# Attention weighted-values stage: hi/lo value halves stacked on 128 partitions, with the probability split, semaphore counts and SBUF overlays reworked to match

A Trainium2 kernel in raw Bass, reviewed for correctness before it was run.

## The reference

~~~python
import numpy as np
import jax
import jax.numpy as jnp
def _softmax(x, axis=-1):
    return jax.nn.softmax(x, axis=axis)
def _gelu(x):
    return jax.nn.gelu(x, approximate=True)
def _silu(x):
    return jax.nn.silu(x)
def _sigmoid(x):
    return jax.nn.sigmoid(x)
def _layernorm(x, axis=-1, eps=1e-05):
    m = jnp.mean(x, axis=axis, keepdims=True)
    v = jnp.var(x, axis=axis, keepdims=True)
    return (x - m) / jnp.sqrt(v + eps)
def _scatter_add(tgt, idx, src, axis=0):
    return tgt.at[idx].add(src)
def _segment_sum(src, seg, n):
    return jax.ops.segment_sum(src, seg, n)
kernel_name = 'mk_flamingo_gated_d1_seqx_r8_9073a9'
def setup_inputs(seed: int=0):
    np.random.seed(seed)
    _w = jnp.asarray
    def _rec_inputs():
        import jax
        import jax.numpy as jnp
        _rk = jax.random.key(seed)
        x = 7.22e-05 + 1 * jax.random.normal(jax.random.fold_in(_rk, 1), (32, 64, 512), jnp.float32)
        _lenS = 64 - jax.random.randint(jax.random.fold_in(_rk, 7), (32,), 0, max(1, 64 // 4) + 1, jnp.int32)
        _lenS2 = 64 - jax.random.randint(jax.random.fold_in(_rk, 8), (32,), 0, max(1, 64 // 4) + 1, jnp.int32)
        _ctx_4096P = jax.random.normal(jax.random.fold_in(_rk, 11), (32, 16, 512), jnp.float32)
        _ctx_4096c = jax.random.dirichlet(jax.random.fold_in(_rk, 511), 0.3 * jnp.ones((16,), jnp.float32), (32, 64))
        _ctx_4096t = jnp.einsum('bsk,bkd->bsd', _ctx_4096c, _ctx_4096P)
        _ctx_4096t = _ctx_4096t * jax.lax.rsqrt(jnp.mean(jnp.square(_ctx_4096t)) + 1e-12) * 0.953939
        ctx_4096 = 4.13588e-05 + 0.999923 * (_ctx_4096t + 0.3 * jax.random.normal(jax.random.fold_in(_rk, 611), (32, 64, 512), jnp.float32))
        _g = jax.random.normal(jax.random.fold_in(_rk, 9001), (2, 1), jnp.float32)
        _g = jnp.sign(_g) * jnp.maximum(jnp.abs(_g), 1.0) + (_g == 0) * 1.0
        g_xattn = _g[0]
        g_ffn = _g[1]
        return (x, ctx_4096, g_xattn, g_ffn)
    x, ctx_4096, g_xattn, g_ffn = _rec_inputs()
    def _L0_xattn_setup():
        import jax, jax.numpy as jnp
        import numpy as np
        B, S, D = (1, 256, 512)
        H, HKV, DK, DV = (32, 8, 128, 128)
        key = jax.random.key(seed)
        ks = jax.random.split(key, 7)
        std = 0.02
        return {'q': jax.random.normal(ks[0], (B, S, D), jnp.float32), 'k': jax.random.normal(ks[1], (B, S, D), jnp.float32), 'v': jax.random.normal(ks[2], (B, S, D), jnp.float32), 'Wq': jax.random.normal(ks[3], (H * DK, D), jnp.float32) * std, 'Wk': jax.random.normal(ks[4], (HKV * DK, D), jnp.float32) * std, 'Wv': jax.random.normal(ks[5], (HKV * DV, D), jnp.float32) * std, 'Wd': jax.random.normal(ks[6], (D, H * DV), jnp.float32) * std}
    _L0_xattn_all = _L0_xattn_setup()
    _L0_xattn_in = {k: v for k, v in _L0_xattn_all.items() if k in ('Wq', 'Wk', 'Wv', 'Wd')}
    del _L0_xattn_all
    def _L0_ffn_setup():
        import jax, jax.numpy as jnp
        import numpy as np
        B, S, H, I, R = (4, 32, 512, 1792, 4)
        def _anemll_linear(x, w, su, sv):
            w_eff = w * (su @ sv)
            return jnp.einsum('bsh,oh->bso', x, w_eff)
        key = jax.random.key(seed)
        ks = jax.random.split(key, 10)
        sd = 0.02
        return {'x': jax.random.normal(ks[0], (B, S, H), dtype=jnp.float32), 'gate_w': jax.random.normal(ks[1], (I, H), dtype=jnp.float32) * sd, 'gate_su': jax.random.normal(ks[2], (I, R), dtype=jnp.float32) * 0.5, 'gate_sv': jax.random.normal(ks[3], (R, H), dtype=jnp.float32) * 0.5, 'up_w': jax.random.normal(ks[4], (I, H), dtype=jnp.float32) * sd, 'up_su': jax.random.normal(ks[5], (I, R), dtype=jnp.float32) * 0.5, 'up_sv': jax.random.normal(ks[6], (R, H), dtype=jnp.float32) * 0.5, 'down_w': jax.random.normal(ks[7], (H, I), dtype=jnp.float32) * sd, 'down_su': jax.random.normal(ks[8], (H, R), dtype=jnp.float32) * 0.5, 'down_sv': jax.random.normal(ks[9], (R, I), dtype=jnp.float32) * 0.5}
    _L0_ffn_all = _L0_ffn_setup()
    _L0_ffn_in = {k: v for k, v in _L0_ffn_all.items() if k in ('gate_w', 'gate_su', 'gate_sv', 'up_w', 'up_su', 'up_sv', 'down_w', 'down_su', 'down_sv')}
    del _L0_ffn_all
    return {'x': x, 'ctx_4096': ctx_4096, 'g_xattn': g_xattn, 'g_ffn': g_ffn, 'L0_xattn_Wq': _L0_xattn_in['Wq'], 'L0_xattn_Wk': _L0_xattn_in['Wk'], 'L0_xattn_Wv': _L0_xattn_in['Wv'], 'L0_xattn_Wd': _L0_xattn_in['Wd'], 'L0_ffn_gate_w': _L0_ffn_in['gate_w'], 'L0_ffn_gate_su': _L0_ffn_in['gate_su'], 'L0_ffn_gate_sv': _L0_ffn_in['gate_sv'], 'L0_ffn_up_w': _L0_ffn_in['up_w'], 'L0_ffn_up_su': _L0_ffn_in['up_su'], 'L0_ffn_up_sv': _L0_ffn_in['up_sv'], 'L0_ffn_down_w': _L0_ffn_in['down_w'], 'L0_ffn_down_su': _L0_ffn_in['down_su'], 'L0_ffn_down_sv': _L0_ffn_in['down_sv']}
def reference(x, ctx_4096, g_xattn, g_ffn, L0_xattn_Wq, L0_xattn_Wk, L0_xattn_Wv, L0_xattn_Wd, L0_ffn_gate_w, L0_ffn_gate_su, L0_ffn_gate_sv, L0_ffn_up_w, L0_ffn_up_su, L0_ffn_up_sv, L0_ffn_down_w, L0_ffn_down_su, L0_ffn_down_sv):
    import jax
    import jax.numpy as jnp
    def _L0_xattn_ref(q, k, v, Wq, Wk, Wv, Wd):
        import jax, jax.numpy as jnp
        import numpy as np
        B, S, D = (1, 256, 512)
        H, HKV, DK, DV = (32, 8, 128, 128)
        b, s, _ = q.shape
        exp = H // HKV
        Q = (q @ Wq.T).reshape(b, s, HKV, exp, DK)
        K = (k @ Wk.T).reshape(b, s, HKV, DK)
        V = (v @ Wv.T).reshape(b, s, HKV, DV)
        scale = DK ** (-0.5)
        scores = jnp.einsum('bqhed,bkhd->bheqk', Q, K) * scale
        causal = jnp.tril(jnp.ones((s, s), dtype=bool))
        scores = jnp.where(causal, scores, jnp.finfo(scores.dtype).min)
        probs = jax.nn.softmax(scores, axis=-1)
        attn = jnp.einsum('bheqk,bkhd->bqhed', probs, V)
        attn = attn.reshape(b, s, H * DV)
        return attn @ Wd.T
    def _L0_ffn_ref(x, gate_w, gate_su, gate_sv, up_w, up_su, up_sv, down_w, down_su, down_sv):
        import jax, jax.numpy as jnp
        import numpy as np
        B, S, H, I, R = (4, 32, 512, 1792, 4)
        def _anemll_linear(x, w, su, sv):
            w_eff = w * (su @ sv)
            return jnp.einsum('bsh,oh->bso', x, w_eff)
        a = _anemll_linear(x, gate_w, gate_su, gate_sv)
        b = _anemll_linear(x, up_w, up_su, up_sv)
        d = jax.nn.silu(a) * b
        return _anemll_linear(d, down_w, down_su, down_sv)
    x = x + jnp.tanh(g_xattn[0]) * _L0_xattn_ref(_layernorm(x, axis=-1), ctx_4096, ctx_4096, L0_xattn_Wq, L0_xattn_Wk, L0_xattn_Wv, L0_xattn_Wd)
    x = x + jnp.tanh(g_ffn[0]) * _L0_ffn_ref(_layernorm(x, axis=-1), L0_ffn_gate_w, L0_ffn_gate_su, L0_ffn_gate_sv, L0_ffn_up_w, L0_ffn_up_su, L0_ffn_up_sv, L0_ffn_down_w, L0_ffn_down_su, L0_ffn_down_sv)
    return x
_drawn_inputs = setup_inputs
def setup_inputs(seed=0):
    import zlib
    import numpy as np
    out = dict(_drawn_inputs(seed))
    spreads = {}
    factors = {}
    for name, (base, spread) in spreads.items():
        noise = np.random.default_rng([zlib.crc32(name.encode()), seed]).standard_normal(out[name].shape)
        drawn = base * np.exp(spread * noise) if base else spread * noise
        out[name] = jnp.asarray(drawn.astype(out[name].dtype))
    for name, factor in factors.items():
        out[name] = (out[name] * factor).astype(out[name].dtype)
    return out
~~~

## The kernel before

This version passed the check below.

Parts that the change does not touch are left out, as marked.

~~~python
from contextlib import ExitStack
import concourse.bass as bass
from concourse import mybir
F32 = mybir.dt.float32
F32R = mybir.dt.float32r
ALU = mybir.AluOpType
ACT = mybir.ActivationFunctionType
AX = mybir.AxisListType
ds = bass.ds
P = 128
B, S, D = 32, 64, 512
T = B * S
TT = T // P
KC = D // P
HKV, G, DK = 8, 4, 128
C = 256
NCH = T // C
CB = C // S
CT = C // P
NU = HKV * NCH
NORM = NU - NCH + 3
I = 1792
NJ = I // P
NP = 3 * NJ
FC = 512
NFC = T // FC
FT = FC // P
NIG = NJ // 2
R = 4
SCALE = float(DK) ** -0.5
MASKED = -3.0e38
EPS = 1e-5
def bass_flamingo_gated_block(nc, x, ctx_t, g_xattn, g_ffn, w1, wq, wd, wf, sf_l, sf_r, out):
    with ExitStack() as es:
        def sb(name, shape, dt=F32, stack=es):
            return stack.enter_context(nc.sbuf_tensor(name, shape, dt))
        def sem(name):
            return es.enter_context(nc.semaphore(name))
        kd = nc.dram_tensor("k_scratch", [HKV, NCH, P, C], F32).ap()
        vd = nc.dram_tensor("v_scratch", [HKV, NCH, P, CT, DK], F32).ap()
        ed = nc.dram_tensor("ffn_eff_scratch", [NP, P, D], F32).ap()
# ... lines 42 to 56 left out
        X = sb("X", [P, TT, D])
        xt_hi = sb("xt_hi", [P, KC, T], F32R)
        with ExitStack() as start:
            w1_raw = sb("w1_raw", [P, 2 * KC * 2, 512], F32, start)
        xt_lo = sb("xt_lo", [P, KC, T], F32R)
        with ExitStack() as one:
            wk_hi = sb("wk_hi", [P, HKV, KC, DK], F32R, one)
            wk_lo = sb("wk_lo", [P, HKV, KC, DK], F32R, one)
            wv_hi = sb("wv_hi", [P, 2, KC, 512], F32R, one)
            wv_lo = sb("wv_lo", [P, 2, KC, 512], F32R, one)
            c_raw = sb("c_raw", [P, KC, C], F32, one)
            c_hi = [sb(f"c_hi{p}", [P, KC, C], F32R, one) for p in range(2)]
            c_lo = [sb(f"c_lo{p}", [P, KC, C], F32R, one) for p in range(2)]
            k_st = sb("k_st", [P, HKV, C], F32, one)
            v_st = sb("v_st", [P, 2, 4, CT, DK], F32, one)
        with ExitStack() as two:
            wq_hi = sb("wq_hi", [P, G, KC, DK], F32R, two)
            wq_lo = sb("wq_lo", [P, G, KC, DK], F32R, two)
            wq_raw = sb("wq_raw", [P, G, KC, DK], F32, two)
            k_sb = sb("k_sb", [P, C], F32, two)
            v_raw = sb("v_raw", [P, CT, DK], F32, two)
            q_sb = sb("q_sb", [P, CB, G, S], F32, two)
            prob = sb("prob", [P, CB * G // 2, S], F32, two)
            wd_hi = sb("wd_hi", [P, 2, G, D], F32R, two)
            wd_lo = sb("wd_lo", [P, 2, G, D], F32R, two)
            wd_raw = sb("wd_raw", [P, G, D], F32, two)
            e_raw = sb("e_raw", [P, D], F32, two)
            e_eff = sb("e_eff", [P, D], F32, two)
            el_raw = sb("el_raw", [P, P], F32, two)
            er_raw = sb("er_raw", [P, D], F32, two)
            el = sb("el", [P, P], F32R, two)
            er = sb("er", [P, D], F32R, two)
            pt_hi = sb("pt_hi", [P, CT, G * S], F32R, two)
            pt_lo = sb("pt_lo", [P, CT, G * S], F32R, two)
            v_hi = sb("v_hi", [P, CT, DK], F32R, two)
            v_lo = sb("v_lo", [P, CT, DK], F32R, two)
            o_hi = sb("o_hi", [P, G, C], F32R, two)
            o_lo = sb("o_lo", [P, G, C], F32R, two)
        with ExitStack() as three:
            d_hi = [sb(f"d_hi{t}", [P, FC], F32R, three) for t in range(2)]
            d_lo = [sb(f"d_lo{t}", [P, FC], F32R, three) for t in range(2)]
            s_sb = [sb(f"s_sb{t}", [P, FC], F32, three) for t in range(2)]
            d_sb = [sb(f"d_sb{t}", [P, FC], F32, three) for t in range(2)]
            sb("over_attention", [P, 4, D], F32, three)
            sb("over_k_v_q_prob", [P, 4, D], F32, three)
            gu_hi = [sb(f"gu_hi{t}", [P, 2, KC, P], F32R, three) for t in range(2)]
            sb("over_wd_hi1", [P, G, D], F32, three)
            gu_lo = [sb(f"gu_lo{t}", [P, 2, KC, P], F32R, three) for t in range(2)]
            sb("over_wd_lo1", [P, G, D], F32, three)
            dn_hi = [sb(f"dn_hi{t}", [P, D], F32R, three) for t in range(2)]
            dn_lo = [sb(f"dn_lo{t}", [P, D], F32R, three) for t in range(2)]
            f_raw = [sb(f"f_raw{t}", [P, 3, D], F32, three) for t in range(1)]
            sb("over_attention_2", [P, 34, P], F32, three)
            f_raw.append(sb("f_raw1", [P, 3, D], F32, three))
        bank = [es.enter_context(nc.psum_tensor(f"bank{i}", [P, 512], F32)) for i in range(8)]
        d_x = sem("d_x")
        d_g = sem("d_g")
        d_w1 = [sem(f"d_w1_{n}") for n in range(8)]
        d_c = sem("d_c")
        d_ko = [sem(f"d_ko{n}") for n in range(4)]
        d_vo = [sem(f"d_vo{n}") for n in range(2)]
        d_k, d_v, d_wq, d_wd = sem("d_k"), sem("d_v"), sem("d_wq"), sem("d_wd")
        d_e, d_eo, d_lr = sem("d_e"), sem("d_eo"), sem("d_lr")
        d_f = [sem(f"d_f{t}") for t in range(2)]
        d_out = sem("d_out")
        g_const, g_pow, g_clo = sem("g_const"), sem("g_pow"), sem("g_clo")
        g_wq, g_wd = sem("g_wq"), sem("g_wd")
        g_f = [sem(f"g_f{t}") for t in range(2)]
        v_const = sem("v_const")
        a_tanh, a_w1, a_chi, a_k, a_xt = sem("a_tanh"), sem("a_w1"), sem("a_chi"), sem("a_k"), sem("a_xt")
        v_wk, v_wvh, v_wv, v_v = sem("v_wk"), sem("v_wvh"), sem("v_wv"), sem("v_v")
        v_bn, v_ln, v_eps, v_xn, v_xt = sem("v_bn"), sem("v_ln"), sem("v_eps"), sem("v_xn"), sem("v_xt")
        p_k, p_v, p_xt = sem("p_k"), sem("p_v"), sem("p_xt")
        p_q, p_s, p_pt, p_o, p_y, p_e = sem("p_q"), sem("p_s"), sem("p_pt"), sem("p_o"), sem("p_y"), sem("p_e")
        a_q, a_exp, a_pt, a_o, a_wq, a_wd = (sem("a_q"), sem("a_exp"), sem("a_pt"), sem("a_o"), sem("a_wq"),
                                             sem("a_wd"))
        v_add, v_max, v_sub, v_sum, v_inv, v_p = (sem("v_add"), sem("v_max"), sem("v_sub"), sem("v_sum"),
                                                  sem("v_inv"), sem("v_p"))
        v_o, v_y, v_e, v_lr = sem("v_o"), sem("v_y"), sem("v_e"), sem("v_lr")
        a_v, v_vl, v_pt = sem("a_v"), sem("v_vl"), sem("v_pt")
        p_g = [sem(f"p_g{t}") for t in range(2)]
        p_d, p_yf = sem("p_d"), sem("p_yf")
# ... lines 139 to 143 left out
        def f32(ap):
            return ap.bitcast(F32)
        def three_pass(eng, to, pairs):
            terms = [t for (ah, al), (bh, bl) in pairs for t in ((ah, bh), (ah, bl), (al, bh))]
            for n, (a, b) in enumerate(terms):
                last = eng.matmul(to, a, b, start=(n == 0), stop=(n == len(terms) - 1))
            return last
        def ln_stats(v, tile, m):
            if not (isinstance(m, int) and m == 0):
                v.wait_ge(v_xn, 2 * m)
            for p in range(2):
                v.bn_stats(bn[:, p, :], X[:, ds(tile + p, 1), :].rearrange("p a d -> p (a d)")).then_inc(v_bn, 1)
            v.wait_ge(v_bn, 2 * m + 2)
            v.tensor_tensor(mean[:, :], bn[:, :, 1], bn[:, :, 4], ALU.add).then_inc(v_ln, 1)
            v.tensor_tensor(half_gap[:, :], bn[:, :, 1], bn[:, :, 4], ALU.subtract).then_inc(v_ln, 1)
            v.tensor_tensor(veps[:, :], bn[:, :, 2], bn[:, :, 5], ALU.add).then_inc(v_ln, 1)
            v.wait_ge(v_ln, 6 * m + 3)
# ... lines 161 to 169 left out
        def ln_apply(v, tile, m):
# ... lines 171 to 173 left out
            for p in range(2):
                v.tensor_scalar(xn[:, p, :], X[:, ds(tile + p, 1), :].rearrange("p a d -> p (a d)"),
                                mean[:, p:p + 1], rstd[:, p:p + 1], ALU.subtract, ALU.mult).then_inc(v_xn, 1)
        def ln_transpose(t, n, p, bk, lag):
            if not (isinstance(n, int) and n < lag):
                t.wait_ge(v_xt, n - lag + 1)
            t.wait_ge(v_xn, n + 1)
            for k in range(KC):
                last = t.transpose(bk[:, k * P:(k + 1) * P], xn[:, p, k * P:(k + 1) * P], ident[:, :])
            last.then_inc(p_xt, 1)
        def ln_hi(a, tile, n, bk):
            a.wait_ge(p_xt, n + 1)
            a.activation(xt_hi[:, :, ds(tile * P, P)], bk[:, :].rearrange("p (k t) -> p k t", k=KC),
                         ACT.Copy).then_inc(a_xt, 1)
        def ln_lo(v, tile, n, bk):
            v.wait_ge(a_xt, n + 1)
            v.tensor_tensor(xt_lo[:, :, ds(tile * P, P)], bk[:, :].rearrange("p (k t) -> p k t", k=KC),
                            f32(xt_hi[:, :, ds(tile * P, P)]), ALU.subtract).then_inc(v_xt, 1)
        block = es.enter_context(nc.Block())
        @block.sync
        def _(sp):
            def load_c(c):
                sp.wait_ge(a_chi, c)
                sp.wait_ge(g_clo, c)
                sp.dma_start(c_raw[:, :, :], ctx_t[ds(c, 1)].rearrange("a p k t -> (a p) k t")).then_inc(d_c, 16)
            def store_k(c):
                for n in range(4):
# ... lines 201 to 204 left out
            def store_v(c):
                for n in range(2):
                    sp.wait_ge(v_v, 4 * c + 2 * n + 2)
                    sp.dma_start(vd.rearrange("h c p t d -> c p h (t d)")[ds(c, 1)]
                                 .rearrange("a p h n -> (a p) h n")[:, 4 * n:4 * n + 4, :],
                                 v_st[:, n, :, :, :].rearrange("p h t d -> p h (t d)")).then_inc(d_vo[n], 16)
# ... lines 211 to 218 left out
                load_w1(n)
            load_c(2)
            store_k(0)
            for n in range(4):
                sp.dma_start(X[:, 4 * n:4 * n + 4, :], x[4 * n:4 * n + 4].rearrange("n p d -> p n d")).then_inc(d_x, 16)
            sp.dma_start(graw[:, 0:1], g_xattn[None, :].to_broadcast([P, 1])).then_inc(d_g, 16)
            sp.dma_start(graw[:, 1:2], g_ffn[None, :].to_broadcast([P, 1])).then_inc(d_g, 16)
            store_v(0)
            with sp.Fori(1, NCH - 2) as c:
                load_c(c + 2)
                store_k(c)
                store_v(c)
            store_k(NCH - 2)
            store_v(NCH - 2)
            def load_k(u):
                sp.dma_start(k_sb[:, :], kd.rearrange("h c p t -> (h c) p t")[ds(u, 1)]
                             .rearrange("a p t -> (a p) t")).then_inc(d_k, 16)
            def load_v(u):
                sp.dma_start(v_raw[:, :, :], vd.rearrange("h c p t d -> (h c) p t d")[ds(u, 1)]
                             .rearrange("a p t d -> (a p) t d")).then_inc(d_v, 16)
            def load_e(m):
                sp.dma_start(e_raw[:, :], wf[ds(m, 1)].rearrange("a p d -> (a p) d")).then_inc(d_e, 16)
            def load_lr(m):
                sp.dma_start(el_raw[:, :], sf_l[ds(m, 1)].rearrange("a p d -> (a p) d")).then_inc(d_lr, 16)
                sp.dma_start(er_raw[:, :], sf_r[ds(m, 1)].rearrange("a p d -> (a p) d")).then_inc(d_lr, 16)
            for n in range(4):
                sp.wait_ge(d_ko[n], 16 * (NCH - 1))
            for n in range(2):
                sp.wait_ge(d_vo[n], 16 * (NCH - 1))
            sp.wait_ge(p_k, 4 * NCH)
            load_k(0)
            load_v(0)
            store_k(NCH - 1)
            store_v(NCH - 1)
            sp.wait_ge(p_v, 4 * NCH)
            load_lr(0)
            load_e(0)
            def unit_dmas(i, e_now, e_next):
                sp.wait_ge(v_vl, i + 1)
                load_v(i + 1)
                sp.wait_ge(p_s, i + 1)
                load_k(i + 1)
                if e_next:
                    sp.wait_ge(v_lr, 5 * i + 5)
                    load_lr(i + 1)
                if e_now:
                    sp.wait_ge(v_e, i + 1)
                    sp.dma_start(ed[ds(i, 1)].rearrange("a p d -> (a p) d"), e_eff[:, :]).then_inc(d_eo, 16)
                if e_next:
                    load_e(i + 1)
            for n in range(4):
                sp.wait_ge(d_ko[n], 16 * NCH)
            for n in range(2):
                sp.wait_ge(d_vo[n], 16 * NCH)
            with sp.Fori(0, NP - 1) as i:
                unit_dmas(i, True, True)
            unit_dmas(NP - 1, True, False)
            def load_f(ig, t):
                sp.dma_start(f_raw[t][:, :, :], ed.rearrange("(j n) p d -> j p n d", n=3)[ds(2 * ig + t, 1)]
                             .rearrange("a p n d -> (a p) n d")).then_inc(d_f[t], 16)
            sp.wait_ge(d_eo, 16 * NP)
            for t in range(2):
                load_f(0, t)
            with sp.Fori(NP, NU - 1) as i:
                unit_dmas(i, False, False)
            with sp.Fori(1, NIG) as ig:
                for t in range(2):
                    sp.wait_ge(g_f[t], 3 * ig)
                    load_f(ig, t)
            with sp.Fori(0, NFC - 1) as c:
                sp.wait_ge(v_yf, FT * ((NIG - 1) * NFC + c + 1))
                sp.dma_start(out[ds(FT * c, FT)].rearrange("n p d -> p n d"),
                             X[:, ds(FT * c, FT), :]).then_inc(d_out, 16)
            for n in range(TT - FT, TT):
                sp.wait_ge(v_yf, FT * (NIG - 1) * NFC + n + 1)
# ... lines 294 to 296 left out
        def _(pe):
            pe.wait_ge(g_const, 6)
            def keys(c, p, first):
                pe.wait_ge(a_chi, c + 1)
                pe.wait_ge(g_clo, c + 1)
                for h in range(HKV):
# ... lines 303 to 310 left out
                    if h % 2:
                        last.then_inc(p_k, 1)
            def values(c, p, first):
                for n in range(4):
# ... lines 315 to 338 left out
            def queries(u):
# ... lines 340 to 343 left out
                for e in range(G):
# ... lines 345 to 350 left out
                    if e % 2:
                        last.then_inc(p_q, 1)
            def effective(m):
                pe.wait_ge(v_lr, 5 * m + 5)
                if not (isinstance(m, int) and m == 0):
                    pe.wait_ge(v_e, m)
                pe.matmul(bank[3][:, :], el[:, :], er[:, :], start=True, stop=True).then_inc(p_e, 1)
            def prob_transposes(u):
                pe.wait_ge(v_p, u + 1)
                for s in range(4):
                    last = pe.transpose(bank[2][:, s * P:(s + 1) * P],
                                        prob[:, 2 * s:2 * s + 2, :].rearrange("p b k -> p (b k)"), ident[:, :])
                last.then_inc(p_pt, 1)
            def output(u, t):
                if t == 0:
                    pe.wait_ge(a_o, 2 * u + 2)
                    pe.wait_ge(v_o, 2 * u + 2)
                    pe.wait_ge(g_wd, 4 * (u // NCH) + 4)
                par = (u // NCH) % 2
                if not (isinstance(u, int) and u == 0):
                    pe.wait_ge(v_y, 2 * u + t - 1)
                three_pass(pe, bank[6 + t][:, :],
                           [((o_hi[:, e, t * P:(t + 1) * P], o_lo[:, e, t * P:(t + 1) * P]),
                             (wd_hi[:, ds(par, 1), e, :].rearrange("p a d -> p (a d)"),
                              wd_lo[:, ds(par, 1), e, :].rearrange("p a d -> p (a d)"))) for e in range(G)]
                           ).then_inc(p_y, 1)
            def weighted_values(u):
                pe.wait_ge(a_pt, u + 1)
                pe.wait_ge(v_pt, u + 1)
                pe.wait_ge(v_vl, u + 1)
                if not (isinstance(u, int) and u == 0):
                    pe.wait_ge(v_o, 2 * u)
                for t in range(CT):
                    for q, (vv, pp) in enumerate(((v_hi, pt_hi), (v_hi, pt_lo), (v_lo, pt_hi))):
                        for b in range(2):
                            last = pe.matmul(bank[4 + b][:, t * 256:(t + 1) * 256], vv[b * S:(b + 1) * S, t, :],
                                             pp[b * S:(b + 1) * S, t, :], start=(q == 0), stop=(q == 2))
                last.then_inc(p_o, 1)
            def scores(u):
                pe.wait_ge(a_q, 2 * u + 2)
                pe.wait_ge(d_k, 16 * (u + 1))
                if not (isinstance(u, int) and u == 0):
                    pe.wait_ge(v_pt, u)
                for t in range(CT):
                    for e in range(2):
                        for b in range(2):
                            n = (t * 2 + e) * 2 + b
                            cb = 2 * t + b
                            last = pe.matmul(bank[2][:, n * S:(n + 1) * S],
                                             q_sb[:, cb, 2 * e:2 * e + 2, :].rearrange("p e s -> p (e s)"),
                                             k_sb[:, cb * S:(cb + 1) * S], start=True, stop=True)
                last.then_inc(p_s, 1)
            def gate_or_up(ig, c, t, n):
                u = NFC * ig + c
                if isinstance(ig, int) and ig == 0:
                    pe.wait_ge(a_xt, TT + FT * (c + 1))
                    pe.wait_ge(v_xt, TT + FT * (c + 1))
                pe.wait_ge(g_f[t], 3 * ig + 2)
                if not (isinstance(u, int) and u == 0):
                    pe.wait_ge(v_m, 2 * u + t - 1)
                at = ds(c * FC, FC)
                return three_pass(pe, bank[2 * t + n][:, :],
                                  [((gu_hi[t][:, n, k, :], gu_lo[t][:, n, k, :]), (xt_hi[:, k, at], xt_lo[:, k, at]))
                                   for k in range(KC)])
            def gate_up(ig, c, t):
                gate_or_up(ig, c, t, 0)
                gate_or_up(ig, c, t, 1).then_inc(p_g[t], 1)
            def step(i, with_e=False, norm_of=None):
                if isinstance(i, int) and i == NU:
                    pe.wait_ge(a_q, 2 * NU)
                    gate_up(0, 0, 0)
                else:
# ... lines 423 to 432 left out
                weighted_values(i - 1)
                if not (isinstance(i, int) and i >= NU):
                    scores(i)
            pe.wait_ge(a_k, 4 * NCH)
            queries(0)
            transposes(NCH - 2)
            pe.wait_ge(v_v, 4 * NCH)
            scores(0)
            queries(1)
            transposes(NCH - 1)
            prob_transposes(0)
            effective(0)
            weighted_values(0)
            scores(1)
            step(2, True)
            pe.wait_ge(a_xt, TT)
            pe.wait_ge(v_xt, TT)
            with pe.Fori(3, NP + 1) as i:
                step(i, True)
            with pe.Fori(NP + 1, NORM) as i:
                step(i)
            with pe.Fori(NORM, NU) as i:
                step(i, norm_of=i - NORM)
            step(NU, norm_of=NU - NORM)
            pe.wait_ge(v_pt, NU)
            gate_or_up(0, 0, 1, 0)
            for t in range(CT):
                output(NU - 1, t)
                ln_transpose(pe, 2 * TT - 4 + t, t, bank[3], 1)
            gate_up(0, 1, 0)
            pe.wait_ge(v_o, 2 * NU)
            transposes(TT - 1)
            pe.wait_ge(v_xt, 2 * TT - 2)
            gate_or_up(0, 0, 1, 1).then_inc(p_g[1], 1)
            def down(ig, c, t):
                u = NFC * ig + c
                pe.wait_ge(g_f[t], 3 * ig + 3)
                pe.wait_ge(v_d, 2 * u + t + 1)
                for n in range(FT):
                    if t == 0 and not (isinstance(u, int) and u == 0):
                        pe.wait_ge(v_yf, FT * (u - 1) + n + 1)
                    for q, (a, w) in enumerate(((d_hi, dn_hi), (d_hi, dn_lo), (d_lo, dn_hi))):
                        last = pe.matmul(bank[4 + n][:, :], a[t][:, n * P:(n + 1) * P], w[t][:, :],
                                         start=(t == 0 and q == 0), stop=(t == 1 and q == 2))
                    if t == 1:
                        last.then_inc(p_yf, 1)
                if t == 0:
                    last.then_inc(p_d, 1)
            pe.wait_ge(v_y, 2 * NU)
            pe.wait_ge(v_xt, 2 * TT)
            down(0, 0, 0)
# ... lines 484 to 503 left out
        def _(a):
            def chi(c, p):
                a.wait_ge(d_c, 16 * (c + 1))
                if not (isinstance(c, int) and c < 2):
                    a.wait_ge(p_v, 4 * (c - 1))
                a.activation(c_hi[p][:, :, :], c_raw[:, :, :], ACT.Copy).then_inc(a_chi, 1)
            def keys_out(c, first):
                for n in range(4):
# ... lines 512 to 514 left out
                    a.activation(k_st[:, 2 * n:2 * n + 2, :],
                                 bank[n % 2][:, :].rearrange("p (h t) -> p h t", h=2), ACT.Copy).then_inc(a_k, 1)
            chi(0, 0)
            for n in range(HKV):
                a.wait_ge(d_w1[n // 2], 16)
                a.activation(wk_hi[:, n, :, :].rearrange("p k d -> p (k d)"), w1_raw[:, n, :],
                             ACT.Copy).then_inc(a_w1, 1)
            chi(1, 1)
            keys_out(0, True)
# ... lines 524 to 527 left out
            def norm_hi(m):
                for p in range(2):
                    ln_hi(a, 2 * m + p, 2 * m + p, bank[4 + p])
            def chunk(c, q, last):
                if not last:
                    chi(c + 1, 1 - q)
# ... lines 534 to 540 left out
            chunk(NCH - 2, 0, False)
            chunk(NCH - 1, 1, True)
            def split_queries(h):
                a.wait_ge(d_wq, 16 * (h + 1))
                if not (isinstance(h, int) and h == 0):
                    a.wait_ge(p_q, 2 * NCH * h)
                for e in range(G):
                    a.activation(wq_hi[:, e, :, :].rearrange("p k d -> p (k d)"),
                                 wq_raw[:, e, :, :].rearrange("p k d -> p (k d)"), ACT.Copy).then_inc(a_wq, 1)
            def split_output(h):
                a.wait_ge(d_wd, 16 * (h + 1))
                for e in range(G):
                    a.activation(wd_hi[:, ds(h % 2, 1), e, :].rearrange("p a d -> p (a d)"), wd_raw[:, e, :],
                                 ACT.Copy).then_inc(a_wd, 1)
            def queries_out(u):
                if not (isinstance(u, int) and u == 0):
                    a.wait_ge(p_s, u)
                for n in range(2):
                    a.wait_ge(p_q, 2 * u + n + 1)
                    a.activation(q_sb[:, :, 2 * n:2 * n + 2, :].rearrange("p b e s -> p e b s"),
                                 bank[n][:, :].rearrange("p (e b s) -> p e b s", e=2, b=CB),
                                 ACT.Copy).then_inc(a_q, 1)
            def exponentials(u):
                a.wait_ge(v_sub, u + 1)
                a.activation(prob[:, :, :], prob[:, :, :], ACT.Exp, scale=SCALE).then_inc(a_exp, 1)
            def probs_hi(u):
                a.wait_ge(p_pt, u + 1)
                if not (isinstance(u, int) and u == 0):
                    a.wait_ge(p_o, u)
                a.activation(pt_hi[:, :, :].rearrange("p t k -> p (t k)"), bank[2][:, :], ACT.Copy).then_inc(a_pt, 1)
            def values_hi(u):
                a.wait_ge(d_v, 16 * (u + 1))
                if not (isinstance(u, int) and u == 0):
                    a.wait_ge(p_o, u)
                a.activation(v_hi[:, :, :], v_raw[:, :, :], ACT.Copy).then_inc(a_v, 1)
            def out_hi(u):
                if not (isinstance(u, int) and u == 0):
                    a.wait_ge(p_y, 2 * u)
                a.wait_ge(p_o, u + 1)
                for b in range(2):
                    a.activation(o_hi[:, :, :].rearrange("p e (t b s) -> p b t e s", t=CT, b=2)[:, b],
                                 bank[4 + b][:, :].rearrange("p (t e s) -> p t e s", t=CT, e=G),
                                 ACT.Copy).then_inc(a_o, 1)
            def split_gu(ig, t):
                a.wait_ge(d_f[t], 16 * (ig + 1))
                if not (isinstance(ig, int) and ig == 0):
                    a.wait_ge(p_g[t], NFC * ig)
                for n in range(2):
                    a.activation(gu_hi[t][:, n, :, :].rearrange("p k d -> p (k d)"), f_raw[t][:, n, :],
                                 ACT.Copy).then_inc(a_f[t], 1)
            def split_dn(ig, t):
                if not (isinstance(ig, int) and ig == 0):
                    d_used(a, NFC * ig, t)
                a.activation(dn_hi[t][:, :], f_raw[t][:, 2, :], ACT.Copy).then_inc(a_f[t], 1)
            def silu_and_hi(u, t):
                a.wait_ge(p_g[t], u + 1)
# ... lines 597 to 600 left out
                if not (isinstance(u, int) and u == 0):
                    d_used(a, u, t)
                a.activation(d_hi[t][:, :], d_sb[t][:, :], ACT.Copy).then_inc(a_d, 1)
            a.wait_ge(p_k, 4 * NCH)
            split_queries(0)
# ... lines 606 to 614 left out
            values_hi(0)
            def step(q, norm_of=None, norm_before=True):
                probs_hi(q - 2)
                if isinstance(q, int) and q == 2:
# ... lines 619 to 656 left out
            ln_hi(a, TT - 3, 2 * TT - 3, bank[3])
            def group(ig, first, last):
                for c in (0, None, NFC - 1):
                    if c is None:
# ... lines 661 to 681 left out
        def _(v):
# ... lines 683 to 685 left out
            for n in range(HKV):
                v.wait_ge(a_w1, n + 1)
                v.tensor_tensor(wk_lo[:, n, :, :].rearrange("p k d -> p (k d)"), w1_raw[:, n, :],
                                f32(wk_hi[:, n, :, :]).rearrange("p k d -> p (k d)"),
                                ALU.subtract).then_inc(v_wk, 1)
            for n in range(2 * KC):
                half, k = n // KC, n % KC
# ... lines 693 to 695 left out
                v.tensor_tensor(wv_lo[:, half, k, :], w1_raw[:, HKV + n, :], f32(wv_hi[:, half, k, :]),
                                ALU.subtract).then_inc(v_wv, 1)
            def values_out(c, first):
                for n in range(4):
# ... lines 700 to 722 left out
            def masked_minus_max(u):
# ... lines 724 to 732 left out
                v.tensor_tensor(prob[:, :, :], prob[:, :, :],
                                row_max[:, :].rearrange("p (n o) -> p n o", o=1).broadcast_to(rows),
                                ALU.subtract).then_inc(v_sub, 1)
            def normalised(u):
                v.wait_ge(a_exp, u + 1)
# ... lines 738 to 743 left out
                                ALU.mult).then_inc(v_p, 1)
            def effective(m):
                v.wait_ge(p_e, m + 1)
                v.wait_ge(d_e, 16 * (m + 1))
                if not (isinstance(m, int) and m == 0):
                    v.wait_ge(d_eo, 16 * m)
                v.tensor_tensor(e_eff[:, :], bank[3][:, :], e_raw[:, :], ALU.mult).then_inc(v_e, 1)
            def split_lr(m):
                v.wait_ge(d_lr, 32 * (m + 1))
                if not (isinstance(m, int) and m == 0):
                    v.wait_ge(p_e, m)
                v.tensor_copy(el[:, :], el_raw[:, :]).then_inc(v_lr, 1)
                v.tensor_copy(er[:, :], er_raw[:, :]).then_inc(v_lr, 1)
                v.wait_ge(v_lr, 5 * m + 2)
                for to, raw, at in ((el, el_raw, slice(64, 128)), (er, er_raw, slice(32, 64)),
                                    (er, er_raw, slice(96, 128))):
                    v.tensor_tensor(to[at, :], raw[at, :], f32(to[at, :]), ALU.subtract).then_inc(v_lr, 1)
            def probs_lo(u):
                v.wait_ge(a_pt, u + 1)
                if not (isinstance(u, int) and u == 0):
                    v.wait_ge(p_o, u)
                v.tensor_tensor(pt_lo[:, :, :].rearrange("p t k -> p (t k)"), bank[2][:, :],
                                f32(pt_hi[:, :, :]).rearrange("p t k -> p (t k)"), ALU.subtract).then_inc(v_pt, 1)
            def values_lo(u):
                v.wait_ge(a_v, u + 1)
                if not (isinstance(u, int) and u == 0):
                    v.wait_ge(p_o, u)
                v.tensor_tensor(v_lo[:, :, :], v_raw[:, :, :], f32(v_hi[:, :, :]), ALU.subtract).then_inc(v_vl, 1)
            def out_lo(u):
                if not (isinstance(u, int) and u == 0):
                    v.wait_ge(p_y, 2 * u)
                for b in range(2):
                    v.wait_ge(a_o, 2 * u + b + 1)
                    part = [o[:, :, :].rearrange("p e (t b s) -> p b t e s", t=CT, b=2)[:, b] for o in (o_lo, o_hi)]
                    v.tensor_tensor(part[0], bank[4 + b][:, :].rearrange("p (t e s) -> p t e s", t=CT, e=G),
                                    f32(part[1]), ALU.subtract).then_inc(v_o, 1)
            def add_to_x(u, t):
                v.wait_ge(p_y, 2 * u + t + 1)
                at = X[:, ds(CT * (u % NCH) + t, 1), :].rearrange("p a d -> p (a d)")
                v.scalar_tensor_tensor(at, bank[6 + t][:, :], tg[:, 0:1], at, ALU.mult, ALU.add).then_inc(v_y, 1)
            def step(i, with_e=False, e_next=False, norm_of=None, stats_of=None):
                masked_minus_max(i - 1)
                if norm_of is not None:
                    ln_apply(v, 2 * norm_of, norm_of + NCH)
                normalised(i - 1)
                if with_e:
# ... lines 790 to 797 left out
                out_lo(i - 1)
                if not (isinstance(i, int) and i >= NU):
                    values_lo(i)
                if e_next:
# ... lines 802 to 826 left out
            def product(u, t):
# ... lines 828 to 833 left out
                if not first:
                    d_used(v, u, t)
                v.tensor_tensor(d_lo[t][:, :], d_sb[t][:, :], f32(d_hi[t][:, :]), ALU.subtract).then_inc(v_d, 1)
            def add_ffn(u):
                for n in range(FT):
                    v.wait_ge(p_yf, FT * u + n + 1)
                    at = X[:, ds(FT * (u % NFC) + n, 1), :].rearrange("p a d -> p (a d)")
                    v.scalar_tensor_tensor(at, bank[4 + n][:, :], tg[:, 1:2], at, ALU.mult, ALU.add).then_inc(v_yf, 1)
            ln_apply(v, TT - 4, 2 * NCH - 2)
            product(0, 0)
            for t in range(2):
                add_to_x(NU - 1, t)
                ln_lo(v, TT - 4 + t, 2 * TT - 4 + t, bank[3])
            v.wait_ge(v_y, 2 * NU)
            norm(TT - 2, 2 * NCH - 1)
            for p in range(2):
# ... lines 850 to 857 left out
        def _(g):
# ... lines 859 to 866 left out
            def clo(c, p):
                g.wait_ge(a_chi, c + 1)
                g.tensor_tensor(c_lo[p][:, :, :], c_raw[:, :, :], f32(c_hi[p][:, :, :]), ALU.subtract).then_inc(g_clo, 1)
            clo(0, 0)
            clo(1, 1)
# ... lines 872 to 879 left out
            def load_queries(h):
                g.dma_start(wq_raw[:, :, :, :].rearrange("p e k d -> p (e k d)"),
                            wq[ds(h, 1)].rearrange("a p n -> (a p) n")).then_inc(d_wq, 16)
            def load_output(h):
                g.dma_start(wd_raw[:, :, :].rearrange("p e d -> p (e d)"),
                            wd[ds(h, 1)].rearrange("a p n -> (a p) n")).then_inc(d_wd, 16)
            def queries_lo(h):
                for e in range(G):
                    g.wait_ge(a_wq, 4 * h + e + 1)
                    g.tensor_tensor(wq_lo[:, e, :, :], wq_raw[:, e, :, :], f32(wq_hi[:, e, :, :]),
                                    ALU.subtract).then_inc(g_wq, 1)
            def output_lo(h):
                for e in range(G):
                    g.wait_ge(a_wd, 4 * h + e + 1)
                    g.tensor_tensor(wd_lo[:, ds(h % 2, 1), e, :].rearrange("p a d -> p (a d)"), wd_raw[:, e, :],
                                    f32(wd_hi[:, ds(h % 2, 1), e, :]).rearrange("p a d -> p (a d)"),
                                    ALU.subtract).then_inc(g_wd, 1)
            g.wait_ge(p_k, 4 * NCH)
            load_queries(0)
# ... lines 899 to 912 left out
            def ffn_lo(ig):
                for t in range(2):
                    for n in range(2):
                        g.wait_ge(a_f[t], 3 * ig + n + 1)
                        g.tensor_tensor(gu_lo[t][:, n, :, :].rearrange("p k d -> p (k d)"), f_raw[t][:, n, :],
                                        f32(gu_hi[t][:, n, :, :]).rearrange("p k d -> p (k d)"),
                                        ALU.subtract).then_inc(g_f[t], 1)
                for t in range(2):
                    g.wait_ge(a_f[t], 3 * ig + 3)
                    g.tensor_tensor(dn_lo[t][:, :], f_raw[t][:, 2, :], f32(dn_hi[t][:, :]),
                                    ALU.subtract).then_inc(g_f[t], 1)
            ffn_lo(0)
            with g.Fori(NCH + 1, 2 * NCH) as m:
# ... lines 926 to 928 left out
def kernel(**inputs):
# ... lines 930 to 959 left out
    args = [nc.dram_tensor(f"in_{k}", v.shape, F32, kind="ExternalInput").ap() for k, v in arrays.items()]
    out = nc.dram_tensor("out", [TT, P, D], F32, kind="ExternalOutput").ap()
# ... lines 962 to 965 left out
~~~

## The change

The change shortens the probabilities-times-values product by filling the contraction dimension of the PE array. The value block is loaded into both partition halves, so `v_hl` holds the rounded part of a batch in one half and its remainder in the other. `pt_hh` holds the rounded probabilities in both halves. One 128-row matmul then gives hi·hi plus lo·hi, and one 64-row matmul adds hi·lo, so two matmuls per batch replace three. Semaphore counts and the overlay paddings are rescaled for the larger buffers.

~~~diff
--- before.py
+++ after.py
@@ -73,9 +73,9 @@
             wq_hi = sb("wq_hi", [P, G, KC, DK], F32R, two)
             wq_lo = sb("wq_lo", [P, G, KC, DK], F32R, two)
             wq_raw = sb("wq_raw", [P, G, KC, DK], F32, two)
             k_sb = sb("k_sb", [P, C], F32, two)
-            v_raw = sb("v_raw", [P, CT, DK], F32, two)
+            v_raw = sb("v_raw", [P, 2, CT, DK], F32, two)
             q_sb = sb("q_sb", [P, CB, G, S], F32, two)
             prob = sb("prob", [P, CB * G // 2, S], F32, two)
             wd_hi = sb("wd_hi", [P, 2, G, D], F32R, two)
             wd_lo = sb("wd_lo", [P, 2, G, D], F32R, two)
@@ -85,29 +85,28 @@
             el_raw = sb("el_raw", [P, P], F32, two)
             er_raw = sb("er_raw", [P, D], F32, two)
             el = sb("el", [P, P], F32R, two)
             er = sb("er", [P, D], F32R, two)
-            pt_hi = sb("pt_hi", [P, CT, G * S], F32R, two)
+            pt_hh = sb("pt_hh", [P, 2, CT, G * S], F32R, two)
             pt_lo = sb("pt_lo", [P, CT, G * S], F32R, two)
-            v_hi = sb("v_hi", [P, CT, DK], F32R, two)
-            v_lo = sb("v_lo", [P, CT, DK], F32R, two)
+            v_hl = sb("v_hl", [P, 2, CT, DK], F32R, two)
             o_hi = sb("o_hi", [P, G, C], F32R, two)
             o_lo = sb("o_lo", [P, G, C], F32R, two)
         with ExitStack() as three:
             d_hi = [sb(f"d_hi{t}", [P, FC], F32R, three) for t in range(2)]
             d_lo = [sb(f"d_lo{t}", [P, FC], F32R, three) for t in range(2)]
             s_sb = [sb(f"s_sb{t}", [P, FC], F32, three) for t in range(2)]
             d_sb = [sb(f"d_sb{t}", [P, FC], F32, three) for t in range(2)]
             sb("over_attention", [P, 4, D], F32, three)
-            sb("over_k_v_q_prob", [P, 4, D], F32, three)
+            sb("over_k_v_q_prob", [P, 9, C], F32, three)
             gu_hi = [sb(f"gu_hi{t}", [P, 2, KC, P], F32R, three) for t in range(2)]
             sb("over_wd_hi1", [P, G, D], F32, three)
             gu_lo = [sb(f"gu_lo{t}", [P, 2, KC, P], F32R, three) for t in range(2)]
             sb("over_wd_lo1", [P, G, D], F32, three)
             dn_hi = [sb(f"dn_hi{t}", [P, D], F32R, three) for t in range(2)]
             dn_lo = [sb(f"dn_lo{t}", [P, D], F32R, three) for t in range(2)]
             f_raw = [sb(f"f_raw{t}", [P, 3, D], F32, three) for t in range(1)]
-            sb("over_attention_2", [P, 34, P], F32, three)
+            sb("over_attention_2", [P, 38, P], F32, three)
             f_raw.append(sb("f_raw1", [P, 3, D], F32, three))
         bank = [es.enter_context(nc.psum_tensor(f"bank{i}", [P, 512], F32)) for i in range(8)]
         d_x = sem("d_x")
         d_g = sem("d_g")
@@ -233,10 +232,12 @@
             def load_k(u):
                 sp.dma_start(k_sb[:, :], kd.rearrange("h c p t -> (h c) p t")[ds(u, 1)]
                              .rearrange("a p t -> (a p) t")).then_inc(d_k, 16)
             def load_v(u):
-                sp.dma_start(v_raw[:, :, :], vd.rearrange("h c p t d -> (h c) p t d")[ds(u, 1)]
-                             .rearrange("a p t d -> (a p) t d")).then_inc(d_v, 16)
+                for copy in range(2):
+                    sp.dma_start(v_raw[copy * S:(copy + 1) * S, :, :, :].rearrange("p b t d -> p b (t d)"),
+                                 vd.rearrange("h c (b p) t d -> (h c) p b (t d)", b=2)[ds(u, 1)]
+                                 .rearrange("a p b n -> (a p) b n")).then_inc(d_v, 16)
             def load_e(m):
                 sp.dma_start(e_raw[:, :], wf[ds(m, 1)].rearrange("a p d -> (a p) d")).then_inc(d_e, 16)
             def load_lr(m):
                 sp.dma_start(el_raw[:, :], sf_l[ds(m, 1)].rearrange("a p d -> (a p) d")).then_inc(d_lr, 16)
@@ -253,9 +254,9 @@
             sp.wait_ge(p_v, 4 * NCH)
             load_lr(0)
             load_e(0)
             def unit_dmas(i, e_now, e_next):
-                sp.wait_ge(v_vl, i + 1)
+                sp.wait_ge(v_vl, 2 * i + 2)
                 load_v(i + 1)
                 sp.wait_ge(p_s, i + 1)
                 load_k(i + 1)
                 if e_next:
@@ -374,24 +375,27 @@
                              (wd_hi[:, ds(par, 1), e, :].rearrange("p a d -> p (a d)"),
                               wd_lo[:, ds(par, 1), e, :].rearrange("p a d -> p (a d)"))) for e in range(G)]
                            ).then_inc(p_y, 1)
             def weighted_values(u):
-                pe.wait_ge(a_pt, u + 1)
-                pe.wait_ge(v_pt, u + 1)
-                pe.wait_ge(v_vl, u + 1)
+                pe.wait_ge(a_pt, 4 * u + 4)
+                pe.wait_ge(v_pt, 2 * u + 2)
+                pe.wait_ge(v_vl, 2 * u + 2)
                 if not (isinstance(u, int) and u == 0):
                     pe.wait_ge(v_o, 2 * u)
                 for t in range(CT):
-                    for q, (vv, pp) in enumerate(((v_hi, pt_hi), (v_hi, pt_lo), (v_lo, pt_hi))):
-                        for b in range(2):
-                            last = pe.matmul(bank[4 + b][:, t * 256:(t + 1) * 256], vv[b * S:(b + 1) * S, t, :],
-                                             pp[b * S:(b + 1) * S, t, :], start=(q == 0), stop=(q == 2))
+                    for b in range(2):
+                        pe.matmul(bank[4 + b][:, t * 256:(t + 1) * 256], v_hl[:, b, t, :], pt_hh[:, b, t, :],
+                                  start=True, stop=False)
+                    for b in range(2):
+                        last = pe.matmul(bank[4 + b][:, t * 256:(t + 1) * 256], v_hl[b * S:(b + 1) * S, b, t, :],
+                                         pt_lo[b * S:(b + 1) * S, t, :], start=False, stop=True)
                 last.then_inc(p_o, 1)
             def scores(u):
                 pe.wait_ge(a_q, 2 * u + 2)
                 pe.wait_ge(d_k, 16 * (u + 1))
                 if not (isinstance(u, int) and u == 0):
-                    pe.wait_ge(v_pt, u)
+                    pe.wait_ge(a_pt, 4 * u)
+                    pe.wait_ge(v_pt, 2 * u)
                 for t in range(CT):
                     for e in range(2):
                         for b in range(2):
                             n = (t * 2 + e) * 2 + b
@@ -453,9 +457,10 @@
                 step(i)
             with pe.Fori(NORM, NU) as i:
                 step(i, norm_of=i - NORM)
             step(NU, norm_of=NU - NORM)
-            pe.wait_ge(v_pt, NU)
+            pe.wait_ge(a_pt, 4 * NU)
+            pe.wait_ge(v_pt, 2 * NU)
             gate_or_up(0, 0, 1, 0)
             for t in range(CT):
                 output(NU - 1, t)
                 ln_transpose(pe, 2 * TT - 4 + t, t, bank[3], 1)
@@ -566,14 +571,17 @@
             def probs_hi(u):
                 a.wait_ge(p_pt, u + 1)
                 if not (isinstance(u, int) and u == 0):
                     a.wait_ge(p_o, u)
-                a.activation(pt_hi[:, :, :].rearrange("p t k -> p (t k)"), bank[2][:, :], ACT.Copy).then_inc(a_pt, 1)
+                for to in ((0, 1), (1, 0)):
+                    for b in range(2):
+                        a.activation(pt_hh[to[b] * S:(to[b] + 1) * S, b, :, :].rearrange("p t k -> p (t k)"),
+                                     bank[2][b * S:(b + 1) * S, :], ACT.Copy).then_inc(a_pt, 1)
             def values_hi(u):
-                a.wait_ge(d_v, 16 * (u + 1))
+                a.wait_ge(d_v, 32 * (u + 1))
                 if not (isinstance(u, int) and u == 0):
                     a.wait_ge(p_o, u)
-                a.activation(v_hi[:, :, :], v_raw[:, :, :], ACT.Copy).then_inc(a_v, 1)
+                a.activation(v_hl[:, :, :, :], v_raw[:, :, :, :], ACT.Copy).then_inc(a_v, 1)
             def out_hi(u):
                 if not (isinstance(u, int) and u == 0):
                     a.wait_ge(p_y, 2 * u)
                 a.wait_ge(p_o, u + 1)
@@ -758,18 +766,22 @@
                 for to, raw, at in ((el, el_raw, slice(64, 128)), (er, er_raw, slice(32, 64)),
                                     (er, er_raw, slice(96, 128))):
                     v.tensor_tensor(to[at, :], raw[at, :], f32(to[at, :]), ALU.subtract).then_inc(v_lr, 1)
             def probs_lo(u):
-                v.wait_ge(a_pt, u + 1)
                 if not (isinstance(u, int) and u == 0):
                     v.wait_ge(p_o, u)
-                v.tensor_tensor(pt_lo[:, :, :].rearrange("p t k -> p (t k)"), bank[2][:, :],
-                                f32(pt_hi[:, :, :]).rearrange("p t k -> p (t k)"), ALU.subtract).then_inc(v_pt, 1)
+                for b in range(2):
+                    v.wait_ge(a_pt, 4 * u + b + 1)
+                    at = slice(b * S, (b + 1) * S)
+                    v.tensor_tensor(pt_lo[at, :, :].rearrange("p t k -> p (t k)"), bank[2][at, :],
+                                    f32(pt_hh[at, b, :, :]).rearrange("p t k -> p (t k)"),
+                                    ALU.subtract).then_inc(v_pt, 1)
             def values_lo(u):
                 v.wait_ge(a_v, u + 1)
-                if not (isinstance(u, int) and u == 0):
-                    v.wait_ge(p_o, u)
-                v.tensor_tensor(v_lo[:, :, :], v_raw[:, :, :], f32(v_hi[:, :, :]), ALU.subtract).then_inc(v_vl, 1)
+                for b in range(2):
+                    at = slice((1 - b) * S, (2 - b) * S)
+                    v.tensor_tensor(v_hl[at, b, :, :], v_raw[at, b, :, :], f32(v_hl[at, b, :, :]),
+                                    ALU.subtract).then_inc(v_vl, 1)
             def out_lo(u):
                 if not (isinstance(u, int) and u == 0):
                     v.wait_ge(p_y, 2 * u)
                 for b in range(2):
~~~

## The check

The check is the build for the chip, then a run in the instruction-level simulator with its race detector on. The run must end, and the outputs must be finite and agree with the reference within bounds. The ways it can end:

A. it passes
B. a data race: two accesses to the same memory (SBUF, PSUM or DRAM) that nothing orders, a PSUM bank conflict among them
C. a semaphore race: a wait that different increments can meet, or an increment or clear that is not ordered with a wait and can change what the wait sees
D. deadlock or hang: instructions wait on each other for ever, whether the build finds the cycle, the simulator stops, or the run times out
E. NaN or inf turns up in an output or on the way
F. wrong values: finite, but they differ from the reference by more than the check allows
G. a read of memory that was never written or still holds another tile's data, or an access out of bounds
H. the build refuses the kernel: no space, an operand or instruction that the hardware rules do not allow, or a check of the builder such as low-precision accumulation
I. the chip stops the program with an error

## The review, before the run

**PSUM bank 2, ACT against DVE (least trusted).** `probs_hi` used to be one activation, and `probs_lo` waited for it, so the two engines took turns on the bank. It is now four activations in the order `for to in ((0, 1), (1, 0))`. They read partitions 0–63, 64–127, 0–63 and 64–127 of `bank[2]`.

`probs_lo` for b=0 waits only for `a_pt >= 4u+1` and then reads `bank[2][0:64]`. ACT's third activation reads the same 64 partitions and waits for nothing from DVE. The b=1 subtraction waits for `4u+2`, and ACT's fourth activation reads the same half, again unordered.

By the errata-adjusted cycle table, a 512-column PSUM read takes about 570 ns on ACT and 660 ns on DVE. If DVE starts promptly, the third activation begins before the first subtraction ends. Both are reads, so no data hazard exists. The Trainium skill's PSUM page, however, counts two engines on one bank and quadrant as a collision, ACT read with DVE read included. A wait for `4u+4` before either subtraction would close this. The outcome depends on whether the detector applies the bank rule to two reads.

**Bank 2 against PE.** `scores(u)` waits for `a_pt 4u` and `v_pt 2u`. The final `gate_or_up(0, 0, 1, 0)`, which writes bank 2, waits for `4*NU` and `2*NU`. Both are complete.

**Values path.** `load_v` issues two DMAs, 32 increments per unit, and `values_hi` waits for `32 * (u + 1)`. The next load waits for `v_vl >= 2i+2`, after both subtractions and, through `a_v`, after the activation. The `p_o` wait dropped from `values_lo` is implied, because ACT waited for `p_o` before raising `a_v`. `weighted_values` waits for `4u+4`, `2u+2` and `2u+2`, which match four, two and two increments per unit. No new wait cycle appears.

**Layout.** `v_hl[0:64,0]` is hi of batch 0 and `[64:128,0]` its lo. For b=1 the halves swap. `pt_hh[:,b]` is hi of batch b in both halves. The 64-row matmul uses `v_hl[b*S:(b+1)*S, b]`, the hi half, with `pt_lo` on the same partitions. The three products are the old three. The in-place subtraction uses identical input and output patterns, and both SBUF inputs start in one quadrant.

**Accumulation flags.** Each (t, b) group starts and ends before t=1 clears the bank's bits. Batch 0 and batch 1 use separate banks.

**DMA view.** Grouping `(a p)` with `a` of size 1 and a non-matching stride already occurs in `load_f`, so it builds.

**SBUF space and overlays.** Section two grows from 95 to 98 KiB. Section three becomes 104 KiB, with `f_raw1` starting at 98, past attention. `over_k_v_q_prob` is 9 KiB, so `gu_hi` still lies on `wd_hi`'s first parity. With the three 32 KiB tensors the total is 200 KiB plus small tensors, against about 208 usable.

Overlaps with section one move. `prob` now reaches 1 KiB into `wv_hi`, but `scores(0)` follows `wait_ge(v_v, 4 * NCH)`, so that is ordered. `wd_raw` now touches `c_hi1`, `v_hl` lies on the third pair of `k_st`, `o_hi` enters `v_st`, and `o_lo` reaches its second half. These need the last `p_v`, `d_ko` and `d_vo` waits on the consuming engines, directly or through another engine that has waited. Those waits sit in lines not shown and were written for the old offsets, which is a second, smaller way to race.

**Numerics.** The same hi/lo terms are summed in FP32, and every byte of `v_hl`, `pt_hh` and `pt_lo` is written before it is read.

Chances: A 0.33, B 0.54, C 0.01, D 0.02, E 0.01, F 0.03, G 0.01, H 0.04, I 0.01.

Forecast: B

## The result

The version failed with a data race.

~~~text
PsumBankConflict: PSUM bank conflict (core 0): DVE READ(bank2) and the earlier Activation READ(bank2) both use PSUM bank 2, partitions 0-31, and nothing orders them: the earlier instruction is Activation instruction #78 and engine DVE is only synchronized with Activation instructions through #76. Two engines may not access one 2048-byte PSUM bank within the same 32-partition quadrant at the same time, reads included and whether or not their bytes overlap (here partitions 0-63 on Activation and 0-63 on DVE): the bank is one single-ported RAM per partition and the hardware does not arbitrate. On trn2 the NEFF runs to completion and NRT reports TRAINIUM_NC_ERROR_TYPE_PSUM_COLLISION (NRT_EXEC_COMPLETED_WITH_ERR, code 1004), a colliding read can return corrupted data and a colliding Activation or DVE write is mostly dropped; measured for every pairing of a PE write, an Activation read or write and a DVE read or write in one block, clean across quadrants and across banks. Order the two with a semaphore wait, or put them on different banks. (neuron-cc's scheduler fences such pairs, in a pass concourse does not run; Tile serializes the accesses to each PSUM bank.)
Prior Instruction I-3277 : ACT Activation out=[dt.float32r@pt_hh_set+65536:[[1024, 64], [1, 512]]] in=[dt.float32@bank2_set:[[512, 64], [1, 512]], 0, 1, 0] func=ActivationFunctionType.Copy  update:S[a_pt]++1
Current Instruction I-4151 : DVE TensorTensor wait:S[a_pt]>=1 out=[dt.float32r@pt_lo_set:[[512, 64], [1, 512]]] in=[dt.float32@bank2_set:[[512, 64], [1, 512]], dt.float32@pt_hh_set:[[1024, 64], [1, 512]]] op=AluOpType.subtract  update:S[v_pt]++1
~~~

## The repair

A later version passed the same check. Against the failing version:

~~~diff
--- before.py
+++ after.py
@@ -387,19 +387,18 @@
                                   start=True, stop=False)
                     for b in range(2):
                         last = pe.matmul(bank[4 + b][:, t * 256:(t + 1) * 256], v_hl[b * S:(b + 1) * S, b, t, :],
                                          pt_lo[b * S:(b + 1) * S, t, :], start=False, stop=True)
                 last.then_inc(p_o, 1)
             def scores(u):
                 pe.wait_ge(a_q, 2 * u + 2)
                 pe.wait_ge(d_k, 16 * (u + 1))
                 if not (isinstance(u, int) and u == 0):
-                    pe.wait_ge(a_pt, 4 * u)
                     pe.wait_ge(v_pt, 2 * u)
                 for t in range(CT):
                     for e in range(2):
                         for b in range(2):
                             n = (t * 2 + e) * 2 + b
                             cb = 2 * t + b
                             last = pe.matmul(bank[2][:, n * S:(n + 1) * S],
                                              q_sb[:, cb, 2 * e:2 * e + 2, :].rearrange("p e s -> p (e s)"),
                                              k_sb[:, cb * S:(cb + 1) * S], start=True, stop=True)
@@ -452,19 +451,18 @@
             pe.wait_ge(a_xt, TT)
             pe.wait_ge(v_xt, TT)
             with pe.Fori(3, NP + 1) as i:
                 step(i, True)
             with pe.Fori(NP + 1, NORM) as i:
                 step(i)
             with pe.Fori(NORM, NU) as i:
                 step(i, norm_of=i - NORM)
             step(NU, norm_of=NU - NORM)
-            pe.wait_ge(a_pt, 4 * NU)
             pe.wait_ge(v_pt, 2 * NU)
             gate_or_up(0, 0, 1, 0)
             for t in range(CT):
                 output(NU - 1, t)
                 ln_transpose(pe, 2 * TT - 4 + t, t, bank[3], 1)
             gate_up(0, 1, 0)
             pe.wait_ge(v_o, 2 * NU)
             transposes(TT - 1)
             pe.wait_ge(v_xt, 2 * TT - 2)
@@ -566,22 +564,25 @@
                                  bank[n][:, :].rearrange("p (e b s) -> p e b s", e=2, b=CB),
                                  ACT.Copy).then_inc(a_q, 1)
             def exponentials(u):
                 a.wait_ge(v_sub, u + 1)
                 a.activation(prob[:, :, :], prob[:, :, :], ACT.Exp, scale=SCALE).then_inc(a_exp, 1)
             def probs_hi(u):
                 a.wait_ge(p_pt, u + 1)
                 if not (isinstance(u, int) and u == 0):
                     a.wait_ge(p_o, u)
-                for to in ((0, 1), (1, 0)):
-                    for b in range(2):
-                        a.activation(pt_hh[to[b] * S:(to[b] + 1) * S, b, :, :].rearrange("p t k -> p (t k)"),
-                                     bank[2][b * S:(b + 1) * S, :], ACT.Copy).then_inc(a_pt, 1)
+                for b in range(2):
+                    a.activation(pt_hh[b * S:(b + 1) * S, b, :, :].rearrange("p t k -> p (t k)"),
+                                 bank[2][b * S:(b + 1) * S, :], ACT.Copy).then_inc(a_pt, 1)
+                for b in range(2):
+                    a.wait_ge(a_pt, 4 * u + b + 1)
+                    a.activation(pt_hh[(1 - b) * S:(2 - b) * S, b, :, :], f32(pt_hh[b * S:(b + 1) * S, b, :, :]),
+                                 ACT.Copy).then_inc(a_pt, 1)
             def values_hi(u):
                 a.wait_ge(d_v, 32 * (u + 1))
                 if not (isinstance(u, int) and u == 0):
                     a.wait_ge(p_o, u)
                 a.activation(v_hl[:, :, :, :], v_raw[:, :, :, :], ACT.Copy).then_inc(a_v, 1)
             def out_hi(u):
                 if not (isinstance(u, int) and u == 0):
                     a.wait_ge(p_y, 2 * u)
                 a.wait_ge(p_o, u + 1)
~~~

## Which parts matter

Each of these was run through the same check:

- only the part of the repair at lines 396 to 396 (from `pe.wait_ge(a_pt, 4 * u)`) of the failing version: failed with a data race, as before
- only the part of the repair at lines 461 to 461 (from `pe.wait_ge(a_pt, 4 * NU)`) of the failing version: failed with a data race, as before
- only the part of the repair at lines 575 to 578 (from `for to in ((0, 1), (1, 0)):`) of the failing version: passed the check

## Why

The fault is the split of one read of `bank[2]` into four, together with a wait on the other engine that covers only part of them.

Before the change, `probs_hi` read the bank once per unit. `probs_lo` waited for that single increment with `v.wait_ge(a_pt, u + 1)`, so its subtraction could not touch the bank until that ACT read had finished.

After the change `probs_hi` loops `for to in ((0, 1), (1, 0)):` and `for b in range(2):`. Every activation reads `bank[2][b * S:(b + 1) * S, :]`, so the partitions read are 0–63, 64–127, 0–63 and 64–127. The destinations are `pt_hh[0:64, 0]`, `pt_hh[64:128, 1]`, `pt_hh[64:128, 0]` and `pt_hh[0:64, 1]`.

DVE waits with `v.wait_ge(a_pt, 4 * u + b + 1)`. For b=0 that is one increment into the unit. The first activation is done, but the third, on the same 64 partitions, may not have finished or even started. Nothing makes ACT wait for DVE before it.

The tool message fits exactly. `wait:S[a_pt]>=1` solves `4u + b + 1 = 1`, so u=0 and b=0. The ACT instruction writes at offset 65536, which with a partition step of 1024 is partition 64, with 64 rows. That is the destination `pt_hh[64:128, 0]`, the third activation. DVE is "only synchronized with Activation instructions through #76", the first of the four; #78 is the third. Both instructions read `bank2` on partitions 0–63, so they share two quadrants. The second activation (#77) is also unordered with this subtraction, but it reads partitions 64–127, which lie in other quadrants.

The fourth activation and the b=1 subtraction, which waits for `4u+2`, have the same shape on partitions 64–127. The tool stopped at the first pair, so no run shows a report for them.

The lines that cure it are the new body of `probs_hi`. `probs_hi` now reads the bank twice per unit, once per half. The crossed copies take `f32(pt_hh[b * S:(b + 1) * S, b, :, :])` from SBUF. Increment `4u + b + 1` therefore follows the one bank read of half b that `probs_hi` makes in the unit, and the DVE wait, left unchanged, orders the two engines per half. The added `a.wait_ge(a_pt, 4 * u + b + 1)` makes ACT wait for its own SBUF write before it reads it back. This run alone, at lines 575 to 578, passed. It is a cure and not a silenced check: the second visit to the bank is gone.

The two removals on PE, `pe.wait_ge(a_pt, 4 * u)` in `scores` and `pe.wait_ge(a_pt, 4 * NU)` before the final `gate_or_up`, have nothing to do with the fault. Each alone failed as before. They were redundant already, because `weighted_values` of the unit before waits for the same `a_pt` count; in the repaired version `v_pt` at `2 * u` also implies that both ACT bank reads are over.

A smaller edit would keep the four bank reads and make both subtractions wait for `4 * u + 4`. It should order every pair, at the cost of holding DVE back longer; not run.

The runs do not settle whether the two instructions would really overlap in time.

## On a chip

Yes, if the two reads overlap in time. The Trainium skill's page on PSUM reports that an ACT read and a DVE read of one bank and quadrant raised the collision error on every execute of its overlapping-stream test, that the run ends with status 1004, and that colliding readers mostly get wrong data, which here could spoil `pt_hh` and `pt_lo`. That these two instructions overlap in this kernel is not shown; the code only fails to prevent it.

## The review in hindsight

The review was right, in both cause and letter. The deciding step was listing the partition range of each of the four activations, setting them against `4u+1` and `4u+2`, and asking what DVE gives ACT to wait for before the third: "ACT's third activation reads the same 64 partitions and waits for nothing from DVE." The report names exactly that pair.

One flaw is the hedge "The outcome depends on whether the detector applies the bank rule to two reads." The page it had just cited counts reads against reads, and the check lists a PSUM bank conflict among its data races, so a third of the weight on passing was more than the evidence allowed. The timing estimate was also not needed, since the report turns on missing order and not on durations.

The second suspicion, the shifted overlays onto section one, did not materialise: the passing run of lines 575 to 578 keeps the same buffer layout.

## What to carry to other kernels

When one read of a PSUM bank is split into several instructions, recount every wait on the other engines. A wait that covers the first piece does not cover a later piece that returns to the same 32-partition quadrants.
Two reads by different engines still need an order there, although they share no written byte.
If a second copy of the same rounded data is wanted, it can be taken from the SBUF copy already made, after a wait for that write, instead of going back to the bank.
